# A change to a kernel

A Trainium2 kernel in raw Bass. Each change is traced through the code before it is run; then its result is given, and at the end why.

## The inputs

From the reference program:

~~~python
kernel_name = 'mk_flamingo_gated_d2_seqx_r4_9d2ee8'
~~~

The reference program's inputs, by name, type and shape:

~~~text
x: float32 [4, 512, 256]
ctx_1024: float32 [4, 512, 256]
g_xattn: float32 [2]
g_ffn: float32 [2]
L0_xattn_Wq: float32 [256, 256]
L0_xattn_bq: float32 [256]
L0_xattn_Wk: float32 [256, 256]
L0_xattn_bk: float32 [256]
L0_xattn_Wv: float32 [256, 256]
L0_xattn_bv: float32 [256]
L0_xattn_rel_emb: float32 [16, 249]
L0_ffn_W1: float32 [256, 1024]
L0_ffn_b1: float32 [1024]
L0_ffn_quantum_phases: float32 [1024]
L0_ffn_quantum_weights_real: float32 [1024]
L0_ffn_quantum_weights_imag: float32 [1024]
L0_ffn_W2: float32 [1024, 256]
L0_ffn_b2: float32 [256]
L1_xattn_Wq: float32 [256, 256]
L1_xattn_bq: float32 [256]
L1_xattn_Wk: float32 [256, 256]
L1_xattn_bk: float32 [256]
L1_xattn_Wv: float32 [256, 256]
L1_xattn_bv: float32 [256]
L1_xattn_Wo: float32 [256, 256]
L1_xattn_bo: float32 [256]
L1_ffn_ln_gamma: float32 [256]
L1_ffn_ln_beta: float32 [256]
L1_ffn_mu: float32 [256, 16, 16]
L1_ffn_scale: float32 [1]
L1_ffn_w1: float32 [16, 256, 64]
L1_ffn_b1: float32 [16, 64]
L1_ffn_w2: float32 [16, 64, 256]
L1_ffn_b2: float32 [16, 256]
~~~

## The kernel

This version passes the check below. Parts that the changes do not touch are left out, as marked.

~~~python
from contextlib import ExitStack
import concourse.bass as bass
from concourse import mybir
F32 = mybir.dt.float32
F32R = mybir.dt.float32r
BF16 = mybir.dt.bfloat16
FP16 = mybir.dt.float16
ALU = mybir.AluOpType
ACT = mybir.ActivationFunctionType
AX = mybir.AxisListType
P = 128
B, S, D = 4, 512, 256
H = 16
DH = D // H
TOK = B * S
NT = TOK // P
QT = S // P
KC = D // P
F = 1024
FT = F // P
E_, SL, HID = 16, 16, 64
ES = E_ * SL
# ... lines 23 to 60 left out
            def _(pool):
                for sem in self.sems:
                    pool.sem_clear(sem)
# ... lines 64 to 66 left out
    def sb(self, name, shape, dt=F32):
        return self.ctx.enter_context(self.nc.sbuf_tensor(name, shape, dt))
# ... lines 69 to 80 left out
    chain, sin_in, sin_out, tanh_done = s("ld_chain"), s("ld_sinin"), s("ld_sinout"), s("ld_tanh")
# ... lines 82 to 84 left out
        def sb(name, shape, dt=F32):
            return local.enter_context(nc.sbuf_tensor(name, shape, dt))
# ... lines 87 to 89 left out
        turned = [local.enter_context(nc.psum_tensor(f"turned{i}", [P, 512], F32)) for i in range(4)]
# ... lines 91 to 150 left out
            def _(pool):
                pool.memset(k.ident[:, :], 0.0).then_inc(zeroed, 1)
                pool.memset(antif[:, :], 0.0).then_inc(zeroed, 1)
                pool.memset(k.ones[:, :], 1.0).then_inc(zeroed, 1)
                pool.wait_ge(zeroed, 3)
                pool.affine_select(out=k.ident[:, :], in_=k.ident[:, :], compare_op=ALU.not_equal, fill=1.0,
                                   base=0, pattern=[[-1, P]], channel_multiplier=1).then_inc(diag, 1)
                pool.affine_select(out=antif[:, :], in_=antif[:, :], compare_op=ALU.not_equal, fill=1.0,
                                   base=1 - P, pattern=[[1, P]], channel_multiplier=1).then_inc(diag, 1)
                pool.wait_ge(diag, 2)
                pool.tensor_scalar(k.anti[:, :], antif[:, :], 1.0, 0.0, ALU.mult, ALU.add).then_inc(ident_done, 1)
                pool.tensor_scalar(k.identb[:, :], k.ident[:, :], 1.0, 0.0, ALU.mult, ALU.add).then_inc(ident_done, 1)
                pool.wait_ge(ident_done, 2)
            @block.tensor
            def _(pe):
                pe.wait_ge(diag, 2)
                pe.wait_ge(loaded, LOADS)
                for n in range(4):
                    for ic in range(KC):
                        for oc in range(KC):
                            last = pe.transpose(turned[n][:, ic * D + oc * P:ic * D + oc * P + P],
                                                wraw[:, n, oc, ic * P:ic * P + P], k.ident[:, :])
                    last.then_inc(wt_ready, 1)
# ... lines 174 to 176 left out
                def then(ins):
                    step[0] += 1
                    ins.then_inc(chain, 1)
                    dve.wait_ge(chain, step[0])
# ... lines 181 to 222 left out
    stats, aggr, eps_done, sd_done, rstd_done, normed, turned, taken = map(
        s, ("stats", "aggr", "eps", "sd", "rstd", "normed", "turned", "taken"))
    AHEAD_BANKS = 2 * KC
    with ExitStack() as local:
        def sb(n, shape, dt=F32):
            return local.enter_context(nc.sbuf_tensor(f"{name}_{n}", shape, dt))
        st = sb("st", [P, NT, 6])
# ... lines 230 to 233 left out
        xn = sb("xn", [P, 2, QT, D])
# ... lines 235 to 263 left out
            def _(act):
                act.sem_inc(taken, AHEAD_BANKS)
                if norm:
                    act.wait_ge(eps_done, 1)
                    act.activation(sd[:, :], var[:, :], ACT.Sqrt).then_inc(sd_done, 1)
                with act.Fori(0, B // 2) as i:
                    for e in range(2):
                        for c in range(KC):
                            act.wait_ge(turned, i * 2 * KC + e * KC + c + 1 + AHEAD_BANKS)
                            act.activation(dst[:, c, bass.ds(i * 2 * S + e * S, S)], bank[e][c][:, :],
                                           ACT.Copy).then_inc(taken, 1)
            @block.tensor
            def _(pe):
                pe.sem_inc(turned, AHEAD_BANKS)
                with pe.Fori(0, B // 2) as i:
                    for e in range(2):
                        pe.wait_ge(normed, i * 2 * QT + e * QT + QT)
                        pe.wait_ge(taken, i * 2 * KC + e * KC + KC)
                        for c in range(KC):
                            for j in range(QT):
                                last = pe.transpose(bank[e][c][:, j * P:j * P + P],
                                                    xn[:, e, j, c * P:c * P + P], k.ident[:, :])
                            last.then_inc(turned, 1)
def project_phase(k, layer):
# ... lines 288 to 290 left out
    stored = [s(f"stored{u}") for u in range(2 * KC)]
# ... lines 292 to 294 left out
    scale = (DH ** -0.5, 1.0)
    moving = (k.hT, k.ctxT)
    RING = 2 * KC
    with ExitStack() as local:
        def sb(n, shape, dt=F32):
            return local.enter_context(nc.sbuf_tensor(f"pr{layer}_{n}", shape, dt))
# ... lines 301 to 305 left out
        bank = [local.enter_context(nc.psum_tensor(f"pr{layer}_bank{i}", [P, S], F32)) for i in range(RING)]
        vbank = [local.enter_context(nc.psum_tensor(f"pr{layer}_vbank{i}", [P, D], F32)) for i in range(2)]
# ... lines 308 to 374 left out
            def _(sp):
                for u in range(RING):
                    sp.sem_inc(stored[u], 16)
                with sp.Fori(0, B) as b:
                    for u, (w, c) in enumerate(units):
                        sp.wait_ge(low_done, b * RING + u + 1 + RING)
                        sp.dma_start(k.parts[w].ap()[:, c * P:c * P + P, bass.ds(b * S, S)].rearrange("n p t -> p n t"),
                                     part[:, u, :, :]).then_inc(stored[u], 16)
                for u in range(RING):
                    sp.wait_ge(stored[u], 16 * (B + 1))
def attention_phase(k, layer):
# ... lines 386 to 395 left out
    max_made, max_taken, scores_made, exp_done = map(s, ("maxmade", "maxtaken", "scores", "exp"))
# ... lines 397 to 399 left out
    ones_done = s("ones")
# ... lines 401 to 404 left out
    with ExitStack() as local:
        def sb(n, shape, dt=F32):
            return local.enter_context(nc.sbuf_tensor(f"at{layer}_{n}", shape, dt))
# ... lines 408 to 411 left out
        mx = sb("mx", [P, 2, NT])
# ... lines 413 to 439 left out
        with nc.Block() as block:
# ... lines 441 to 471 left out
            def _(pe):
                pe.sem_inc(pv_done, RING)
                def maxima(i, d, j):
                    buf, b = d // B % STACKS, d % B
                    if b == 0 and j == 0:
                        pe.wait_ge(stack_in[buf], i * (LOADS * 16) + (d // BODY + 1) * LOADS * 16)
                    g, m = divmod(j, MG)
                    if m == 0:
                        pe.wait_ge(max_taken, i * (BODY * MGU) + d * MGU + g + 1)
                    mm = pe.matmul(mbank[g % 2][:, m, :], qs[0:KROWS, buf, b * S + j * P:b * S + j * P + P],
                                   ks[0:KROWS, buf, b * S:b * S + S], start=True, stop=True)
                    if m == MG - 1:
                        mm.then_inc(max_made, 1)
# ... lines 485 to 500 left out
                def values(i, d, kt):
# ... lines 502 to 511 left out
                    for qt in range(QT):
                        pe.matmul(obank[buf][:, qt * 64:qt * 64 + VW], hi(buf, kt, qt), k.v[:, b * QT + kt, h, :],
                                  start=kt == 0 and qt == 0, stop=False, skip_group_check=True)
                        mm = pe.matmul(obank[buf][:, qt * 64:qt * 64 + VLO], remn[:, buf, kt, qt * P:qt * P + P],
                                       k.v[:, b * QT + kt, h, 0:VLO], start=False, stop=kt == QT - 1,
                                       skip_group_check=True)
# ... lines 518 to 528 left out
                def slot(i, c, now, ahead):
# ... lines 530 to 542 left out
            def _(act):
                act.sem_inc(exp_done, 2)
                act.sem_inc(out_taken, 2)
                def exp(i, d, kt):
# ... lines 547 to 561 left out
                def slot(i, c, now, ahead):
# ... lines 563 to 571 left out
            def _(dve):
                dve.sem_inc(max_taken, 2)
                def maxima(i, d, g):
                    dve.wait_ge(max_made, i * (BODY * MGU) + d * MGU + g + 1)
                    buf, t = d // B % 2, d % B * QT + g * MG
                    if biased:
                        dve.memset(tick[:, g:g + 1], 0.0)
                        for m in range(MG):
                            end = (g * MG + m) * P + S
                            last = slab[:, d // B % STACKS, end - 1:end]
                            back = bass.AP(slab, last.offset, [list(last.ap[0]), [-1, S]])
# ... lines 583 to 589 left out
                def negate(a, i, c, buf):
# ... lines 591 to 608 left out
                def slot(i, c, now, ahead):
# ... lines 610 to 619 left out
            def _(pool):
# ... lines 621 to 631 left out
                def remainders(i, d):
                    for kt in range(QT):
                        if not on_dve(d, kt):
                            pool.wait_ge(exp_done, i * (BODY * QT) + d * QT + kt + 1 + 2)
# ... lines 636 to 640 left out
                def slot(i, c, now, ahead):
# ... lines 642 to 649 left out
def combine(k, dve, chain_sem, start, t, out, gate):
    parts = k.oraw[:, t, :, 1:VW].rearrange("p h (n d) -> p h d n", n=3)
    dve.tensor_reduce(k.osum[:, t % 2, :, :], parts, AX.X, ALU.add).then_inc(chain_sem, 1)
    dve.reciprocal(k.orec[:, t % 2, :], k.oraw[:, t, :, 0]).then_inc(chain_sem, 1)
    dve.wait_ge(chain_sem, start + 2)
    rec = k.orec[:, t % 2, :].unsqueeze(2).to_broadcast([P, H, DH])
# ... lines 656 to 658 left out
def residual0_phase(k, a):
    nc = k.nc
    chain, w_in = k.sem("r0_chain"), k.sem("r0_w")
    with nc.Block() as block:
        @block.sync
        def _(sp):
            sp.dma_start(k.w1[:, :, :], a["L0_ffn_W1"].rearrange("(c p) f -> p c f", p=P)).then_inc(w_in, 16)
            sp.dma_start(k.w2[:, :, :], a["L0_ffn_W2"].rearrange("(c p) d -> p c d", p=P)).then_inc(w_in, 16)
            sp.wait_ge(w_in, 32)
        @block.vector
        def _(dve):
            n = 0
            for t in range(NT):
                o = k.o[:, t % 2, :]
                n = combine(k, dve, chain, n, t, o, None)
                dve.wait_ge(chain, n)
                dve.scalar_tensor_tensor(out=k.x[:, t, :], in0=o, scalar=k.gate[:, 0:1], in1=k.x[:, t, :],
                                         op0=ALU.mult, op1=ALU.add)
def residual1_phase(k):
    nc = k.nc
    chain, turned, turned_out, made, added = (k.sem("r1_" + n) for n in ("chain", "turned", "turnedout", "made", "added"))
    with ExitStack() as local:
        oT = local.enter_context(nc.sbuf_tensor("r1_oT", [P, 2, KC, P], F32))
        tb = [local.enter_context(nc.psum_tensor(f"r1_tb{i}", [P, KC, P], F32)) for i in range(2)]
        yb = [local.enter_context(nc.psum_tensor(f"r1_yb{i}", [P, D], F32)) for i in range(2)]
        with nc.Block() as block:
            @block.vector
            def _(dve):
                n = 0
                for t in range(NT + 2):
                    if t < NT:
                        if t >= 2:
                            dve.wait_ge(turned, t - 1)
                        n = combine(k, dve, chain, n, t, k.o[:, t % 2, :], None)
                    if t >= 2:
                        u = t - 2
                        dve.wait_ge(made, u + 1)
                        dve.scalar_tensor_tensor(out=k.x[:, u, :], in0=yb[u % 2][:, :], scalar=k.gate[:, 1:2],
                                                 in1=k.x[:, u, :], op0=ALU.mult, op1=ALU.add).then_inc(added, 1)
            @block.gpsimd
            def _(pool):
                for t in range(NT):
                    pool.wait_ge(added, t + 1)
                    pool.tensor_tensor(k.x[:, t, :], k.x[:, t, :], k.bob[:, :], ALU.add)
            @block.scalar
            def _(act):
                for t in range(NT):
                    act.wait_ge(turned, t + 1)
                    if t >= 2:
                        act.wait_ge(made, t - 1)
                    act.activation(oT[:, t % 2], tb[t % 2][:, :, :], ACT.Copy).then_inc(turned_out, 1)
            @block.tensor
            def _(pe):
                for t in range(NT + 1):
                    if t < NT:
                        pe.wait_ge(chain, 3 * t + 3)
                        if t >= 2:
                            pe.wait_ge(turned_out, t - 1)
                        for c in range(KC):
                            last = pe.transpose(tb[t % 2][:, c, :], k.o[:, t % 2, c * P:c * P + P], k.ident[:, :])
                        last.then_inc(turned, 1)
                    if t >= 1:
                        u = t - 1
                        pe.wait_ge(turned_out, u + 1)
                        if u >= 2:
                            pe.wait_ge(added, u - 1)
                        for c in range(KC):
                            last = pe.matmul(yb[u % 2][:, :], oT[:, u % 2, c, :], k.wt1[:, 3, c, :],
                                             start=c == 0, stop=c == KC - 1)
                        last.then_inc(made, 1)
def ffn_phase(k):
    nc = k.nc
    s = lambda n: k.sem("ff_" + n)
    h_made, turns_done, whole_done, frac_done, sin_done, mixed, act_done, y_made, y_taken = map(
        s, ("hmade", "turns", "whole", "frac", "sin", "mixed", "act", "ymade", "ytaken"))
    with ExitStack() as local:
        def sb(n, shape, dt=F32):
            return local.enter_context(nc.sbuf_tensor("ff_" + n, shape, dt))
        turns, whole, frac, sine, mix, hid = (sb(n, [P, 2, S]) for n in ("turns", "whole", "frac", "sine", "mix", "hid"))
        hb = [local.enter_context(nc.psum_tensor(f"ff_hb{i}", [P, S], F32)) for i in range(4)]
        yb = [local.enter_context(nc.psum_tensor(f"ff_yb{i}", [P, D], F32)) for i in range(QT)]
        with nc.Block() as block:
            @block.tensor
            def _(pe):
                pe.sem_inc(y_made, 2)
                with pe.Fori(0, B) as b:
                    def hidden(f):
                        pe.wait_ge(mixed, b * FT + f + 1)
                        for c in range(KC):
                            last = pe.matmul(hb[f % 4][:, :], k.w1[:, c, f * P:f * P + P],
                                             k.hT[:, c, bass.ds(b * S, S)], start=c == 0, stop=c == KC - 1)
                        last.then_inc(h_made, 1)
                    def second(f):
# ... lines 752 to 754 left out
                        for j in range(QT):
                            last = pe.matmul(yb[j][:, :], hid[:, f % 2, j * P:j * P + P], k.w2[:, f, :],
                                             start=f == 0, stop=f == FT - 1, skip_group_check=True)
                        last.then_inc(y_made, 1)
# ... lines 759 to 765 left out
            def _(act):
                with act.Fori(0, B) as b:
                    def sines(f):
                        act.wait_ge(frac_done, b * FT + f + 1)
                        act.activation(sine[:, f % 2, :], frac[:, f % 2, :], ACT.Sin, scale=SIN_SCALE)\
                            .then_inc(sin_done, 1)
                    def relus(f):
                        act.wait_ge(mixed, b * FT + f + 1 + 4)
                        act.wait_ge(y_made, b * FT + f + 1)
                        act.activation(hid[:, f % 2, :], mix[:, f % 2, :], ACT.Relu, bias=k.b1c[:, f:f + 1])\
                            .then_inc(act_done, 1)
                    for f in range(FT + 2):
                        if f < FT:
                            act.wait_ge(h_made, b * FT + f + 1)
                            act.activation(turns[:, f % 2, :], hb[f % 4][:, :], ACT.Identity,
                                           bias=k.phase[:, f:f + 1], scale=0.1 / TWO_PI).then_inc(turns_done, 1)
# ... lines 782 to 786 left out
            def _(dve):
                dve.sem_inc(mixed, 4)
                dve.sem_inc(y_taken, 1)
                with dve.Fori(0, B) as b:
                    def mixes(f):
# ... lines 792 to 794 left out
                        dve.scalar_tensor_tensor(out=mix[:, f % 2, :], in0=sine[:, f % 2, :],
                                                 scalar=k.coef[:, f:f + 1], in1=hb[f % 4][:, :],
                                                 op0=ALU.mult, op1=ALU.add).then_inc(mixed, 1)
                    for f in range(FT + 1):
                        if f < FT:
                            dve.wait_ge(turns_done, b * FT + f + 1)
                            dve.tensor_scalar(whole[:, f % 2, :], turns[:, f % 2, :], ROUND, ROUND,
                                              ALU.add, ALU.subtract).then_inc(whole_done, 1)
# ... lines 803 to 808 left out
                    for j in range(QT):
                        t = bass.ds(b * QT + j, 1)
                        xt = tile_of(k.x, t)
                        ins = dve.scalar_tensor_tensor(out=xt, in0=yb[j][:, :], scalar=k.gate[:, 2:3], in1=xt,
                                                       op0=ALU.mult, op1=ALU.add)
                        ins.then_inc(y_taken, 1)
            @block.gpsimd
            def _(pool):
                with pool.Fori(0, B) as b:
                    for j in range(QT):
                        pool.wait_ge(y_taken, b * QT + j + 2)
                        t = bass.ds(b * QT + j, 1)
                        xt = tile_of(k.x, t)
                        pool.tensor_tensor(xt, xt, k.b2b[:, :], ALU.add)
# ... lines 823 to 830 stand in the diff
        def sb(n, shape, dt=F32):
            return local.enter_context(nc.sbuf_tensor("mn_" + n, shape, dt))
        st = sb("st", [P, NT, 6])
        mv = sb("mv", [P, NT, 2])
        mv2 = sb("mv2", [P, NT, 2])
        var = sb("var", [P, 2, NT])
        sd = sb("sd", [P, 2, NT])
        rstd = sb("rstd", [P, 2, NT])
        norm2 = sb("norm2", [P, NT])
        norm = sb("norm", [P, NT])
        unit = sb("unit", [P, NT])
        junk = sb("junk", [P, D])
        xu = sb("xu", [P, 2, QT, D])
        sq = sb("sq", [P, KC, ES])
        munorm = sb("munorm", [P, ES])
        murec = sb("murec", [P, ES])
        mub = local.enter_context(nc.psum_tensor("mn_mub", [P, ES], F32))
        bank = [local.enter_context(nc.psum_tensor(f"mn_bank{i}", [P, S], F32)) for i in range(2 * KC)]
        with nc.Block() as block:
            @block.vector
            def _(dve):
                n = [0]
                def then(*instructions):
                    for ins in instructions:
                        n[0] += 1
# ... lines 856 to 862 stand in the diff
                dve.tensor_tensor(sq[:, :, :], k.mu[:, :, :], k.mu[:, :, :], ALU.mult).then_inc(mu_sq, 1)
                for m, (src, mvs) in enumerate(((k.x, mv), (k.xn, mv2))):
                    if m == 1:
                        stats(k.xn, mv2)
# ... lines 867 to 878 stand in the diff
                then(*[dve.tensor_tensor(k.mu[:, c, :], k.mu[:, c, :], murec[:, :], ALU.mult) for c in range(KC)])
                dve.wait_ge(sqrt_out, 4)
                then(dve.tensor_scalar(norm[:, :], norm[:, :], NORM_EPS, None, ALU.max))
                then(dve.reciprocal(unit[:, :], norm[:, :]))
                then(dve.tensor_scalar(unit[:, :], unit[:, :], k.scale[:, 0:1], None, ALU.mult))
                for t in range(NT):
# ... lines 885 to 891 stand in the diff
                for m in range(2):
                    act.wait_ge(sqrt_in, m + 1)
                    act.activation(sd[:, m, :], var[:, m, :], ACT.Sqrt).then_inc(sqrt_out, 1)
                act.wait_ge(mu_sum, 1)
                act.activation(munorm[:, :], mub[:, :], ACT.Sqrt).then_inc(sqrt_out, 1)
                for t in range(NT):
# ... lines 898 to 904 stand in the diff
                for b in range(B):
                    for c in range(KC):
                        act.wait_ge(turned, b * KC + c + 1)
                        act.activation(k.hT[:, c, b * S:b * S + S], bank[(b % 2) * KC + c][:, :], ACT.Copy)\
                            .then_inc(taken, 1)
            @block.tensor
            def _(pe):
                pe.wait_ge(mu_sq, 1)
                for c in range(KC):
                    last = pe.matmul(mub[:, :], k.ones[:, :], sq[:, c, :], start=c == 0, stop=c == KC - 1)
                last.then_inc(mu_sum, 1)
                for b in range(B):
                    pe.wait_ge(unit_done, b * QT + QT)
                    if b >= 2:
                        pe.wait_ge(taken, (b - 1) * KC)
                    for c in range(KC):
                        for j in range(QT):
# ... lines 922 to 931 stand in the diff
                sp.dma_start(k.gamma[:, :], row(a["L1_ffn_ln_gamma"])).then_inc(w_in, 16)
                sp.dma_start(k.beta[:, :], row(a["L1_ffn_ln_beta"])).then_inc(w_in, 16)
def experts_phase(k, a, out):
    nc = k.nc
# ... lines 936 to 947 stand in the diff
        def ps(n, shape, dt=F32):
# ... lines 949 to 1136 stand in the diff
        k.x = k.sb("x", [P, NT, D])
        k.gate = k.sb("gate", [P, 4])
        k.ident = k.sb("ident", [P, P])
        k.identb = k.sb("identb", [P, P], BF16)
        k.anti = k.sb("anti", [P, P], F32R)
        k.ones = k.sb("ones", [P, P])
        k.wt1 = k.sb("wt1", [P, 4, KC, D])
        k.bqk = k.sb("bqk", [P, 2, 2, KC])
        k.bvb = k.sb("bvb", [P, 2, D])
        k.bob = k.sb("bob", [P, D])
        k.b2b = k.sb("b2b", [P, D])
        k.b1c = k.sb("b1c", [P, FT])
        k.phase = k.sb("phase", [P, FT])
        k.coef = k.sb("coef", [P, FT])
        k.scale = k.sb("scale", [P, 1])
        k.b1e = k.sb("b1e", [HID, E_])
        k.ext_dram = nc.dram_tensor("ext_bias", (H, EXT), F32, kind="Internal")
        k.parts = [nc.dram_tensor(f"{w}_parts", (3, D, TOK), BF16, kind="Internal") for w in ("query", "key")]
        k.eo_dram = nc.dram_tensor("expert_out", (B, ES, D), F32, kind="Internal")
        k.ctxT = k.sb("ctxT", [P, KC, TOK])
        with nc.sbuf_tensor("v0", [P, NT, H, VW], BF16) as k.v:
            with nc.sbuf_tensor("hT0", [P, KC, TOK], F32) as k.hT, nc.sbuf_tensor("w0", [P, 3, KC, D], F32) as k.w0:
                with nc.sbuf_tensor("ctxin", [P, NT, D], F32) as k.ctxin:
                    load_phase(k, a)
                    turn_phase(k, "tc", k.ctxin, k.ctxT, False)
                turn_phase(k, "t0", k.x, k.hT, True)
                project_phase(k, 0)
            with nc.sbuf_tensor("oraw0", [P, NT, H, VW], F32) as k.oraw:
                attention_phase(k, 0)
                with nc.sbuf_tensor("o0", [P, 2, D], F32) as k.o, nc.sbuf_tensor("osum0", [P, 2, H, DH], F32) as k.osum, \
                        nc.sbuf_tensor("orec0", [P, 2, H], F32) as k.orec, \
                        nc.sbuf_tensor("w1", [P, KC, F], F32) as k.w1, nc.sbuf_tensor("w2", [P, FT, D], F32) as k.w2, \
                        nc.sbuf_tensor("hT1", [P, KC, TOK], F32) as k.hT:
                    residual0_phase(k, a)
                    turn_phase(k, "t1", k.x, k.hT, True)
                    ffn_phase(k)
        k.clear_sems()
        with nc.sbuf_tensor("v1", [P, NT, H, VW], BF16) as k.v:
            with nc.sbuf_tensor("hT2", [P, KC, TOK], F32) as k.hT:
                turn_phase(k, "t2", k.x, k.hT, True)
                project_phase(k, 1)
            with nc.sbuf_tensor("oraw1", [P, NT, H, VW], F32) as k.oraw:
                attention_phase(k, 1)
# ... lines 1180 to 1186 stand in the diff
            experts_phase(k, a, out)
_OUT = ((B, S, D), "float32")
def kernel(**inputs):
    import numpy as np
    from concourse import bacc
    from concourse.bass_utils import run_bass_kernel_spmd
    nc = bacc.Bacc("TRN2", target_bir_lowering=False, num_devices=1)
    arrays, a = {}, {}
    for name, value in inputs.items():
        array = np.ascontiguousarray(value)
        arrays[f"in_{name}"] = array
        a[name] = nc.dram_tensor(f"in_{name}", array.shape, mybir.dt.from_np(array.dtype), kind="ExternalInput").ap()
# ... lines 1199 to 1202 left out
~~~

## The check

Each version is built for the chip and then run in the instruction-level simulator with its race detector on. The run must end, and the outputs must be finite and agree with the reference within bounds. A version can fail by a data race, a semaphore race, a deadlock, NaN or inf, wrong values, a read of memory that it has not written, or a refusal by the build. The simulator fills memory that was never written with NaN and refuses most reads of bytes that still belong to an earlier tile.

## Change 1, to the kernel above

~~~diff
--- before.py
+++ after.py
@@ -823,8 +823,8 @@
 def norm_phase(k, a):
     nc = k.nc
     s = lambda n: k.sem("mn_" + n)
-    chain, sqrt_in, sqrt_out, scaled, squares, unit_done, turned, taken, done = map(
-        s, ("chain", "sqrtin", "sqrtout", "scaled", "squares", "unit", "turned", "taken", "done"))
+    chain, sqrt_in, sqrt_out, scaled, squares, unit_done, turned, taken = map(
+        s, ("chain", "sqrtin", "sqrtout", "scaled", "squares", "unit", "turned", "taken"))
     mu_sq, mu_sum, mu_done = s("musq"), s("musum"), s("mu")
     xn_at, w_in = s("xnat"), s("w")
     with ExitStack() as local:
@@ -856,7 +856,7 @@
                         ins.then_inc(chain, 1)
                     dve.wait_ge(chain, n[0])
                 def stats(src, mv):
-                    then(*[dve.bn_stats(st[:, t, :], src[:, t, 0:D]) for t in range(NT)])
+                    then(*[dve.bn_stats(st[:, t, :], src[:, t, :]) for t in range(NT)])
                     then(*[dve.bn_aggr(mv[:, t, :], st[:, t, :]) for t in range(NT)])
                 stats(k.x, mv)
                 dve.wait_ge(w_in, 48)
@@ -867,12 +867,12 @@
                     dve.tensor_scalar(var[:, m, :], mvs[:, :, 1], LN_EPS, None, ALU.add).then_inc(sqrt_in, 1)
                     dve.wait_ge(sqrt_out, m + 1)
                     then(dve.reciprocal(rstd[:, m, :], sd[:, m, :]))
-                    then(*[dve.tensor_scalar(k.xn[:, t, 0:D], src[:, t, 0:D], mvs[:, t, 0:1],
+                    then(*[dve.tensor_scalar(k.xn[:, t, :], src[:, t, :], mvs[:, t, 0:1],
                                              rstd[:, m, t:t + 1], ALU.subtract, ALU.mult) for t in range(NT)])
-                then(*[dve.tensor_tensor(k.xn[:, t, 0:D], k.xn[:, t, 0:D], k.gamma[:, :], ALU.mult)
+                then(*[dve.tensor_tensor(k.xn[:, t, :], k.xn[:, t, :], k.gamma[:, :], ALU.mult)
                        for t in range(NT)])
                 for t in range(NT):
-                    dve.tensor_tensor(k.xn[:, t, 0:D], k.xn[:, t, 0:D], k.beta[:, :], ALU.add).then_inc(xn_at, 1)
+                    dve.tensor_tensor(k.xn[:, t, :], k.xn[:, t, :], k.beta[:, :], ALU.add).then_inc(xn_at, 1)
                 dve.wait_ge(sqrt_out, 3)
                 then(dve.tensor_scalar(munorm[:, :], munorm[:, :], NORM_EPS, None, ALU.max))
                 then(dve.reciprocal(murec[:, :], munorm[:, :]))
@@ -885,7 +885,7 @@
                     b, j = divmod(t, QT)
                     if b >= 2 and j == 0:
                         dve.wait_ge(turned, KC * (b - 1))
-                    dve.tensor_scalar(xu[:, b % 2, j, :], k.xn[:, t, 0:D], unit[:, t:t + 1], None, ALU.mult)\
+                    dve.tensor_scalar(xu[:, b % 2, j, :], k.xn[:, t, :], unit[:, t:t + 1], None, ALU.mult)\
                         .then_inc(unit_done, 1)
             @block.scalar
             def _(act):
@@ -898,7 +898,7 @@
                     act.wait_ge(xn_at, t + 1)
                     if t:
                         act.wait_ge(squares, t)
-                    act.activation(junk[:, :], k.xn[:, t, 0:D], ACT.Square, accum_out=norm2[:, t:t + 1])\
+                    act.activation(junk[:, :], k.xn[:, t, :], ACT.Square, accum_out=norm2[:, t:t + 1])\
                         .then_inc(squares, 1)
                 act.wait_ge(squares, NT)
                 act.activation(norm[:, :], norm2[:, :], ACT.Sqrt).then_inc(sqrt_out, 1)
@@ -922,10 +922,6 @@
                             last = pe.transpose(bank[(b % 2) * KC + c][:, j * P:j * P + P],
                                                 xu[:, b % 2, j, c * P:c * P + P], k.ident[:, :])
                         last.then_inc(turned, 1)
-            @block.gpsimd
-            def _(pool):
-                pool.memset(k.xn[:, :, D:D + 1], 1.0).then_inc(done, 1)
-                pool.wait_ge(done, 1)
             @block.sync
             def _(sp):
                 sp.dma_start(k.mu[:, :, :], a["L1_ffn_mu"].rearrange("(c p) e s -> p c (e s)", p=P)).then_inc(w_in, 16)
@@ -936,12 +932,13 @@
     s = lambda n: k.sem("me_" + n)
     EC = ES // P
     EH = E_ // EC
-    lg_made, mx_done, mxT_made, mxT_out, rows_in = map(s, ("logits", "mx", "mxT", "mxTout", "rows"))
-    shifted, disp_done, comb_done = map(s, ("shifted", "disp", "comb"))
-    slot_made, rec_done, slot_norm, slotT_made, slotT_out = map(s, ("slot", "rec", "slotnorm", "slotT", "slotTout"))
-    hid_made, gelu_done, exp_made, exp_out, stored, back = map(s, ("hid", "gelu", "exp", "expout", "stored", "back"))
-    w_in, cst, comb_made, comb_rec, added, out_stored = map(s, ("w", "cst", "combmade", "combrec", "added", "outstored"))
-    so_one = s("soone")
+    lg_made, mx_done, exp_done = map(s, ("logits", "mx", "exp"))
+    disp_turned, disp_out, comb_turned, comb_out = map(s, ("dispT", "dispout", "combT", "combout"))
+    slot_made, slot_norm, slotT_made, slotT_out = map(s, ("slot", "slotnorm", "slotT", "slotTout"))
+    rec_done, sums_done = map(s, ("rec", "sums"))
+    hid_made, gelu_done, out_made, out_copied, stored, back = map(
+        s, ("hid", "gelu", "out", "outcopied", "stored", "back"))
+    w_in, ones_done, comb_made, added, out_stored = map(s, ("w", "ones", "combmade", "added", "outstored"))
     with ExitStack() as local:
         def sb(n, shape, dt=F32):
             return local.enter_context(nc.sbuf_tensor("me_" + n, shape, dt))
@@ -949,188 +946,210 @@
             return local.enter_context(nc.psum_tensor("me_" + n, shape, dt))
         ew1 = sb("ew1", [P, KC, E_, HID])
         ew2 = sb("ew2", [HID + 1, E_, D])
-        mx = sb("mx", [P, B, QT + EC])
-        mxT = sb("mxT", [B * (QT + EC), P])
-        rows = sb("rows", [1, B * (QT + EC), P])
-        ones = sb("ones", [1, P])
-        disp = sb("disp", [P, 2, QT, ES])
+        mxs = sb("mxs", [P, B, EC])
+        mxt = sb("mxt", [P, B, QT])
+        sums = sb("sums", [P, B, EC])
+        sumt = sb("sumt", [P, B, QT])
+        recs = sb("recs", [P, B, EC])
+        rect = sb("rect", [P, B, QT])
+        scale = sb("scale", [P, B, QT])
+        eslot = sb("eslot", [P, EC, S])
+        etok = sb("etok", [P, 2, QT, ES])
+        disp = sb("disp", [P, QT, ES])
         comb = sb("comb", [P, B, EC, S])
-        rec = sb("rec", [P, B, EC])
-        slot = sb("slot", [P, 2, D])
+        slot = sb("slot", [P, EC, D])
         slotT = sb("slotT", [P, KC, E_, B, SL])
         hid = sb("hid", [HID + 1, E_, B * SL])
         eo = sb("eo", [B * SL, E_, D])
-        so = sb("so", [P, B, EC, D + 1])
-        crec = sb("crec", [P, NT])
-        lga = ps("lga", [P, QT, ES])
-        lgb = ps("lgb", [P, EC, S])
-        acc = [ps(f"acc{i}", [P, 512]) for i in range(2)]
-        tp = [ps(f"tp{i}", [P, 512]) for i in range(2)]
-        def logits(pe, b, stop):
-            for j in range(QT):
-                t = b * QT + j
-                for c in range(KC):
-                    pe.matmul(lga[:, j, :], k.hT[:, c, t * P:t * P + P], k.mu[:, c, :],
-                              start=c == 0, stop=stop and c == KC - 1, skip_group_check=True)
-            for e in range(EC):
-                for c in range(KC):
-                    last = pe.matmul(lgb[:, e, :], k.mu[:, c, e * P:e * P + P], k.hT[:, c, b * S:b * S + S],
-                                     start=c == 0, stop=stop and c == KC - 1, skip_group_check=True)
-            return last
+        so = sb("so", [P, EC, B, D])
+        lgs = ps("lgs", [P, EC, S])
+        lgt = ps("lgt", [P, QT, ES])
+        tr = ps("tr", [P, 2, 512])
+        acc = ps("acc", [P, EC, D])
+        tp = ps("tp", [P, KC, EC, P])
+        hb = [tr[:, i, :] for i in range(2)]
+        ob = [lgs[:, 0, :], lgs[:, 1, :]]
+        cb = [tr[:, 0, :], tr[:, 1, :], lgt[:, 0:2, :].rearrange("p a s -> p (a s)"),
+              lgt[:, 2:4, :].rearrange("p a s -> p (a s)")]
         with nc.Block() as block:
             @block.tensor
             def _(pe):
-                for b in range(B):
+                def logits(b):
                     if b:
-                        pe.wait_ge(mx_done, 2 * b)
-                    logits(pe, b, True).then_inc(lg_made, 1)
-                pe.wait_ge(mx_done, 2 * B)
-                pe.transpose(tp[0][0:B * (QT + EC), 0:P], mx[:, :, :].rearrange("p b n -> p (b n)"),
-                             k.ident[:, :]).then_inc(mxT_made, 1)
-                pe.wait_ge(rows_in, 16)
-                pe.wait_ge(cst, 2)
-                for b in range(B):
+                        pe.wait_ge(exp_done, 2 * b - 1)
+                    for e in range(EC):
+                        for c in range(KC):
+                            last = pe.matmul(lgs[:, e, :], k.mu[:, c, e * P:e * P + P], k.hT[:, c, b * S:b * S + S],
+                                             start=c == 0, stop=c == KC - 1)
+                    last.then_inc(lg_made, 1)
                     if b:
-                        pe.wait_ge(disp_done, b)
-                        pe.wait_ge(comb_done, b)
-                    r0 = b * (QT + EC)
+                        pe.wait_ge(exp_done, 2 * b)
                     for j in range(QT):
                         t = b * QT + j
                         for c in range(KC):
-                            pe.matmul(lga[:, j, :], k.hT[:, c, t * P:t * P + P], k.mu[:, c, :],
-                                      start=c == 0, stop=False, skip_group_check=True)
-                        pe.matmul(lga[:, j, :], ones[:, :], rows[:, r0 + QT:r0 + QT + EC, :]
-                                  .rearrange("p n t -> p (n t)"), start=False, stop=True, skip_group_check=True)
+                            last = pe.matmul(lgt[:, j, :], k.hT[:, c, t * P:t * P + P], k.mu[:, c, :],
+                                             start=c == 0, stop=c == KC - 1)
+                    last.then_inc(lg_made, 1)
+                def turn_slots(b):
+                    pe.wait_ge(slot_norm, (b + 1) * EC)
+                    if b:
+                        pe.wait_ge(slotT_out, b)
                     for e in range(EC):
                         for c in range(KC):
-                            pe.matmul(lgb[:, e, :], k.mu[:, c, e * P:e * P + P], k.hT[:, c, b * S:b * S + S],
-                                      start=c == 0, stop=False, skip_group_check=True)
-                        last = pe.matmul(lgb[:, e, :], ones[:, :], rows[:, r0:r0 + QT, :]
-                                         .rearrange("p n t -> p (n t)"), start=False, stop=True,
-                                         skip_group_check=True)
-                    last.then_inc(shifted, 1)
-                    pe.wait_ge(disp_done, b + 1)
+                            last = pe.transpose(tp[:, c, e, :], slot[:, e, c * P:c * P + P], k.ident[:, :])
+                    last.then_inc(slotT_made, 1)
+                logits(0)
+                for b in range(B):
+                    pe.wait_ge(exp_done, 2 * b + 1)
+                    if b:
+                        pe.wait_ge(comb_out, b)
+                    for j in range(QT):
+                        for e in range(EC):
+                            last = pe.transpose(tr[:, j // 2, j % 2 * ES + e * P:j % 2 * ES + e * P + P],
+                                                eslot[:, e, j * P:j * P + P], k.ident[:, :])
+                    last.then_inc(disp_turned, 1)
+                    if b + 1 < B:
+                        logits(b + 1)
+                    if b:
+                        turn_slots(b - 1)
+                    pe.wait_ge(exp_done, 2 * b + 2)
+                    pe.wait_ge(disp_out, b + 1)
                     for e in range(EC):
-                        n = b * EC + e
-                        if n >= 2:
-                            pe.wait_ge(slot_norm, n - 1)
                         for j in range(QT):
-                            last = pe.matmul(acc[e][:, 0:D + 1], disp[:, b % 2, j, e * P:e * P + P],
-                                             k.xn[:, b * QT + j, :], start=j == 0, stop=j == QT - 1)
+                            last = pe.transpose(tr[:, e, j * P:j * P + P], etok[:, b % 2, j, e * P:e * P + P],
+                                                k.ident[:, :])
+                    last.then_inc(comb_turned, 1)
+                    if b:
+                        pe.wait_ge(slot_norm, b * EC)
+                    for e in range(EC):
+                        for j in range(QT):
+                            last = pe.matmul(acc[:, e, :], disp[:, j, e * P:e * P + P], k.xn[:, b * QT + j, :],
+                                             start=j == 0, stop=j == QT - 1)
                         last.then_inc(slot_made, 1)
-                    for e in range(EC):
-                        n = b * EC + e
-                        pe.wait_ge(slot_norm, n + 1)
-                        if n >= 2:
-                            pe.wait_ge(slotT_out, n - 1)
+                turn_slots(B - 1)
+                pe.wait_ge(slotT_out, B)
+                pe.wait_ge(comb_out, B)
+                pe.wait_ge(w_in, 64)
+                pe.wait_ge(ones_done, 1)
+                for e in range(E_ + 2):
+                    if e < E_:
+                        if e >= 2:
+                            pe.wait_ge(gelu_done, e - 1)
                         for c in range(KC):
-                            last = pe.transpose(tp[e][:, c * P:c * P + P], slot[:, e, c * P:c * P + P], k.ident[:, :])
-                        last.then_inc(slotT_made, 1)
-                pe.wait_ge(slotT_out, B * EC)
-                pe.wait_ge(w_in, 64)
-                for e in range(E_):
+                            last = pe.matmul(hb[e % 2][0:HID, 0:B * SL], ew1[:, c, e, :],
+                                             slotT[:, c, e, :, :].rearrange("p b s -> p (b s)"),
+                                             start=c == 0, stop=c == KC - 1)
+                        last.then_inc(hid_made, 1)
                     if e >= 2:
-                        pe.wait_ge(gelu_done, e - 1)
-                    for c in range(KC):
-                        last = pe.matmul(acc[e % 2][0:HID, 0:B * SL], ew1[:, c, e, :],
-                                         slotT[:, c, e, :, :].rearrange("p b s -> p (b s)"),
-                                         start=c == 0, stop=c == KC - 1)
-                    last.then_inc(hid_made, 1)
-                pe.wait_ge(cst, 2)
-                for e in range(E_):
-                    pe.wait_ge(gelu_done, e + 1)
-                    if e >= 2:
-                        pe.wait_ge(exp_out, e - 1)
-                    pe.matmul(tp[e % 2][0:B * SL, 0:D], hid[:, e, :], ew2[:, e, :], start=True, stop=True)\
-                        .then_inc(exp_made, 1)
+                        u = e - 2
+                        pe.wait_ge(gelu_done, u + 1)
+                        if u >= 2:
+                            pe.wait_ge(out_copied, u - 1)
+                        pe.matmul(ob[u % 2][0:B * SL, 0:D], hid[:, u, :], ew2[:, u, :], start=True, stop=True)\
+                            .then_inc(out_made, 1)
                 pe.wait_ge(gelu_done, E_)
-                pe.wait_ge(so_one, 1)
-                pe.wait_ge(back, 16 * B)
+                pe.wait_ge(back, 16 * EC)
                 for t in range(NT):
                     b, j = divmod(t, QT)
-                    if t >= 2:
-                        pe.wait_ge(added, t - 1)
+                    if t >= 4:
+                        pe.wait_ge(added, t - 3)
                     for e in range(EC):
-                        last = pe.matmul(acc[t % 2][:, 0:D + 1], comb[:, b, e, j * P:j * P + P], so[:, b, e, :],
+                        last = pe.matmul(cb[t % 4][:, 0:D], comb[:, b, e, j * P:j * P + P], so[:, e, b, :],
                                          start=e == 0, stop=e == EC - 1)
                     last.then_inc(comb_made, 1)
             @block.vector
             def _(dve):
-                dve.memset(ones[:, :], 1.0).then_inc(cst, 1)
-                dve.memset(hid[HID:HID + 1, :, :], 1.0).then_inc(cst, 1)
+                dve.memset(hid[HID:HID + 1, :, :], 1.0).then_inc(ones_done, 1)
+                def maxima(b):
+                    dve.wait_ge(lg_made, 2 * b + 1)
+                    dve.tensor_reduce(mxs[:, b, :], lgs[:, :, :], AX.X, ALU.max, negate=True).then_inc(mx_done, 1)
+                    dve.wait_ge(lg_made, 2 * b + 2)
+                    dve.tensor_reduce(mxt[:, b, :], lgt[:, :, :], AX.X, ALU.max, negate=True).then_inc(mx_done, 1)
+                maxima(0)
                 for b in range(B):
-                    dve.wait_ge(lg_made, b + 1)
-                    dve.tensor_reduce(mx[:, b, 0:QT], lga[:, :, :], AX.X, ALU.max, negate=True).then_inc(mx_done, 1)
-                    dve.tensor_reduce(mx[:, b, QT:QT + EC], lgb[:, :, :], AX.X, ALU.max, negate=True)\
-                        .then_inc(mx_done, 1)
-                for b in range(B):
+                    dve.wait_ge(disp_turned, b + 1)
+                    if b:
+                        dve.wait_ge(slot_made, b * EC)
+                    dve.tensor_copy(disp[:, :, :].rearrange("p j s -> p (j s)"),
+                                    tr[:, :, :].rearrange("p a s -> p (a s)")).then_inc(disp_out, 1)
+                    dve.reciprocal(recs[:, b, :], sums[:, b, :]).then_inc(rec_done, 1)
+                    if b + 1 < B:
+                        maxima(b + 1)
+                    if b:
+                        dve.wait_ge(slotT_made, b)
+                    dve.wait_ge(rec_done, b + 1)
+                    dve.wait_ge(slot_made, (b + 1) * EC)
                     for e in range(EC):
-                        n = b * EC + e
-                        dve.wait_ge(slot_made, n + 1)
-                        dve.reciprocal(rec[:, b, e:e + 1], acc[e][:, D:D + 1]).then_inc(rec_done, 1)
-                        dve.wait_ge(rec_done, n + 1)
-                        if n >= 2:
-                            dve.wait_ge(slotT_made, n - 1)
-                        dve.tensor_scalar(slot[:, e, :], acc[e][:, 0:D], rec[:, b, e:e + 1], None, ALU.mult)\
+                        dve.tensor_scalar(slot[:, e, :], acc[:, e, :], recs[:, b, e:e + 1], None, ALU.mult)\
                             .then_inc(slot_norm, 1)
+                dve.wait_ge(exp_done, 2 * B)
+                dve.reciprocal(rect[:, :, :], sumt[:, :, :]).then_inc(sums_done, 1)
+                dve.wait_ge(sums_done, 1)
+                dve.tensor_scalar(scale[:, :, :], rect[:, :, :], k.gate[:, 3:4], None, ALU.mult).then_inc(sums_done, 1)
                 for e in range(E_):
-                    dve.wait_ge(exp_made, e + 1)
-                    dve.tensor_copy(eo[:, e, :], tp[e % 2][0:B * SL, 0:D]).then_inc(exp_out, 1)
+                    dve.wait_ge(out_made, e + 1)
+                    dve.tensor_copy(eo[:, e, :], ob[e % 2][0:B * SL, 0:D]).then_inc(out_copied, 1)
+                dve.wait_ge(sums_done, 2)
                 for t in range(NT):
+                    b, j = divmod(t, QT)
                     dve.wait_ge(comb_made, t + 1)
-                    dve.reciprocal(crec[:, t:t + 1], acc[t % 2][:, D:D + 1]).then_inc(comb_rec, 1)
-                    dve.wait_ge(comb_rec, 2 * t + 1)
-                    dve.tensor_scalar(crec[:, t:t + 1], crec[:, t:t + 1], k.gate[:, 3:4], None, ALU.mult)\
-                        .then_inc(comb_rec, 1)
-                    dve.wait_ge(comb_rec, 2 * t + 2)
-                    dve.scalar_tensor_tensor(out=k.x[:, t, :], in0=acc[t % 2][:, 0:D], scalar=crec[:, t:t + 1],
+                    dve.scalar_tensor_tensor(out=k.x[:, t, :], in0=cb[t % 4][:, 0:D], scalar=scale[:, b, j:j + 1],
                                              in1=k.x[:, t, :], op0=ALU.mult, op1=ALU.add).then_inc(added, 1)
             @block.scalar
             def _(act):
-                act.wait_ge(mxT_made, 1)
-                act.activation(mxT[:, :], tp[0][0:B * (QT + EC), 0:P], ACT.Copy).then_inc(mxT_out, 1)
+                def take_slots(b):
+                    act.wait_ge(slotT_made, b + 1)
+                    for c in range(KC):
+                        last = act.activation(slotT[:, c, :, b, :], tp[:, c, :, :].rearrange("p h (e s) -> p (h e) s", s=SL),
+                                              ACT.Copy)
+                    last.then_inc(slotT_out, 1)
                 for b in range(B):
-                    act.wait_ge(shifted, b + 1)
+                    act.wait_ge(mx_done, 2 * b + 1)
+                    if b:
+                        act.wait_ge(disp_turned, b)
+                    for e in range(EC):
+                        last = act.activation(eslot[:, e, :], lgs[:, e, :], ACT.Exp, bias=mxs[:, b, e:e + 1],
+                                              accum_out=sums[:, b, e:e + 1])
+                    last.then_inc(exp_done, 1)
+                    act.wait_ge(mx_done, 2 * b + 2)
                     if b >= 2:
-                        act.wait_ge(slot_made, (b - 1) * EC)
-                    act.activation(disp[:, b % 2, :, :], lga[:, :, :], ACT.Exp).then_inc(disp_done, 1)
-                    act.activation(comb[:, b, :, :], lgb[:, :, :], ACT.Exp).then_inc(comb_done, 1)
-                    for e in range(EC):
-                        act.wait_ge(slotT_made, b * EC + e + 1)
-                        for c in range(KC):
-                            last = act.activation(slotT[:, c, e * EH:e * EH + EH, b, :],
-                                                  tp[e][:, c * P:c * P + P].rearrange("p (e s) -> p e s", e=EH),
-                                                  ACT.Copy)
-                        last.then_inc(slotT_out, 1)
+                        act.wait_ge(comb_turned, b - 1)
+                    for j in range(QT):
+                        last = act.activation(etok[:, b % 2, j, :], lgt[:, j, :], ACT.Exp, bias=mxt[:, b, j:j + 1],
+                                              accum_out=sumt[:, b, j:j + 1])
+                    last.then_inc(exp_done, 1)
+                    if b:
+                        take_slots(b - 1)
+                    act.wait_ge(comb_turned, b + 1)
+                    act.activation(comb[:, b, :, :], tr[:, :, :], ACT.Copy).then_inc(comb_out, 1)
+                take_slots(B - 1)
                 for e in range(E_):
                     act.wait_ge(hid_made, e + 1)
-                    act.activation(hid[0:HID, e, :], acc[e % 2][0:HID, 0:B * SL], ACT.Gelu, bias=k.b1e[:, e:e + 1])\
+                    act.activation(hid[0:HID, e, :], hb[e % 2][0:HID, 0:B * SL], ACT.Gelu, bias=k.b1e[:, e:e + 1])\
                         .then_inc(gelu_done, 1)
-            @block.gpsimd
-            def _(pool):
-                pool.memset(so[:, :, :, D:D + 1], 1.0).then_inc(so_one, 1)
             @block.sync
             def _(sp):
-                sp.dma_start(ew1[:, 0], a["L1_ffn_w1"][:, 0:P, :].rearrange("e p h -> p e h")).then_inc(w_in, 16)
-                sp.dma_start(ew1[:, 1], a["L1_ffn_w1"][:, P:D, :].rearrange("e p h -> p e h")).then_inc(w_in, 16)
+                for c in range(KC):
+                    sp.dma_start(ew1[:, c], a["L1_ffn_w1"][:, c * P:c * P + P, :].rearrange("e p h -> p e h"))\
+                        .then_inc(w_in, 16)
                 sp.dma_start(ew2[0:HID], a["L1_ffn_w2"].rearrange("e h d -> h e d")).then_inc(w_in, 16)
                 sp.dma_start(ew2[HID:HID + 1].rearrange("p e d -> p (e d)"),
                              a["L1_ffn_b2"].rearrange("(a e) d -> a (e d)", a=1)).then_inc(w_in, 16)
-                sp.wait_ge(mxT_out, 1)
-                sp.dma_start(rows[:, :, :].rearrange("p n t -> p (n t)"), mxT[:, :]).then_inc(rows_in, 16)
-                sp.wait_ge(exp_out, E_)
-                for b in range(B):
-                    sp.dma_start(k.eo_dram.ap()[b].rearrange("(e s) d -> s e d", s=SL),
-                                 eo[b * SL:b * SL + SL, :, :]).then_inc(stored, 16)
-                sp.wait_ge(stored, 16 * B)
-                for b in range(B):
-                    sp.dma_start(so[:, b, :, 0:D], k.eo_dram.ap()[b].rearrange("(c p) d -> p c d", p=P))\
+                for c in range(EC):
+                    sp.wait_ge(out_copied, (c + 1) * EH)
+                    for b in range(B):
+                        sp.dma_start(k.eo_dram.ap()[b, c * P:c * P + P, :].rearrange("(e s) d -> s e d", s=SL),
+                                     eo[b * SL:b * SL + SL, c * EH:c * EH + EH, :]).then_inc(stored, 16)
+                for c in range(EC):
+                    sp.wait_ge(stored, 16 * B * (c + 1))
+                    sp.dma_start(so[:, c], k.eo_dram.ap()[:, c * P:c * P + P, :].rearrange("b p d -> p b d"))\
                         .then_inc(back, 16)
-                for t in range(NT):
-                    sp.wait_ge(added, t + 1)
+                for t in range(0, NT, 2):
+                    sp.wait_ge(added, t + 2)
                     b, j = divmod(t, QT)
-                    sp.dma_start(out[b, j * P:j * P + P, :], k.x[:, t, :]).then_inc(out_stored, 16)
-                sp.wait_ge(out_stored, 16 * NT)
+                    sp.dma_start(out[b, j * P:(j + 2) * P, :].rearrange("(t p) d -> p t d", p=P), k.x[:, t:t + 2, :])\
+                        .then_inc(out_stored, 16)
+                sp.wait_ge(out_stored, 16 * NT // 2)
 def flamingo_kernel(nc, a, out):
     with ExitStack() as ctx:
         k = Core(nc, ctx)
@@ -1180,7 +1199,7 @@
                 with nc.sbuf_tensor("o1", [P, 2, D], F32) as k.o, nc.sbuf_tensor("osum1", [P, 2, H, DH], F32) as k.osum, \
                         nc.sbuf_tensor("orec1", [P, 2, H], F32) as k.orec:
                     residual1_phase(k)
-        with nc.sbuf_tensor("xn", [P, NT, D + 1], F32) as k.xn, nc.sbuf_tensor("hT3", [P, KC, TOK], F32) as k.hT, \
+        with nc.sbuf_tensor("xn", [P, NT, D], F32) as k.xn, nc.sbuf_tensor("hT3", [P, KC, TOK], F32) as k.hT, \
                 nc.sbuf_tensor("mu", [P, KC, ES], F32) as k.mu, nc.sbuf_tensor("gamma", [P, D], F32) as k.gamma, \
                 nc.sbuf_tensor("beta", [P, D], F32) as k.beta:
             norm_phase(k, a)
~~~

### Trace

1. Hunks in order.
 - norm_phase: semaphore `done` dropped; `k.xn[:, t, 0:D]` becomes `k.xn[:, t, :]`; the gpsimd memset of column D and its wait go.
 - experts_phase semaphores: new set (`exp_done`, `disp_turned`, `disp_out`, `comb_turned`, `comb_out`, and others).
 - Buffers: `mxs, mxt, sums, sumt, recs, rect, scale, eslot, etok[2], disp, comb, slot, slotT, so`; PSUM `lgs, lgt, tr, acc, tp`, with aliases `hb`, `ob`, `cb`.
 - Engine bodies: dispatch from transposed exp(slot logits), combine from transposed exp(token logits); sums by `accum_out`.
 - Stores and loads split per c; output DMA in pairs of tiles.
 - flamingo_kernel: `xn` is [P, NT, D].

2. norm_phase. With `xn` of width D=256, `:` equals `0:D`. `bn_stats` on 256 elements is unchanged. The only gpsimd user of `done` is gone together with its wait. The old matmul read D+1 columns; the new one reads `k.xn[:, b * QT + j, :]`, 256 columns. Closed.

3. PSUM space. `lgs` is 2*512*4 = 4096 B (2 banks). `lgt` 4*256*4 = 4096 (2). `tr` 2 banks. `acc` 2*256*4 = 2048 (1). `tp` 2*2*128*4 = 2048 (1). Total 8 banks, 16 KiB. It fits exactly, since norm_phase's tensors close with their stack. Each matmul output lies in one bank: `lgs[:, e, :]` 2 KiB, `lgt[:, j, :]` 1 KiB, `acc[:, e, :]` half a bank.

4. SBUF space per partition, experts buffers: ew1 2*16*64*4=8192; ew2 16384; mxs 32, mxt 64, sums 32, sumt 64, recs 32, rect 64, scale 64; eslot 4096; etok 8192; disp 4096; comb 4*2*512*4=16384; slot 2048; slotT 2*16*4*16*4=8192; hid 16*64*4=4096; eo 16384; so 8192. Sum about 96.6 KB. Outer: x 16384, wt1 8192, ctxT 2*2048*4=16384, xn 16384, hT3 16384, mu 2048, gamma and beta 2048, bvb 2048, small ones about 5 KB. About 85 KB. The sum is about 182 KB against roughly 208 KiB (213 KB). The old version had disp 8192, rows 24*128*4=12288, mx, so 8224; it was close to the same size. Closed.

5. Accumulation in shared banks. `acc` holds e=0 and e=1 in one bank. The e=0 group runs j=0..3 with start at j=0 and stop at j=3, then e=1 starts and clears the bits of the bank, not the data. e=0 is complete, so its data stays. `lgt[:, j, :]`: the groups are likewise sequential, c inside j. No `skip_group_check` is needed as no two groups are open at once. Transposes into `tr` and `tp` never accumulate. Closed.

6. PE order for b=0. `logits(0)`: lgs e=0,1, lg_made 1; lgt, lg_made 2. DVE `maxima(0)` waits lg_made≥1, reads lgs; ≥2, reads lgt; mx_done 1, 2. ACT waits mx_done≥1, Exp of lgs into eslot with bias mxs, exp_done 1; mx_done≥2, etok, exp_done 2. PE waits exp_done≥1 and transposes eslot into tr: disp_turned 1. `tr[:, j // 2, j % 2 * ES + e * P ...]` is flat j*256+e*128, which matches `disp[p, j, s]`. Then `logits(1)`: exp_done≥1, writes lgs, lg_made 3; exp_done≥2, writes lgt, lg_made 4.
 Could `lg_made` at lgt collide with an ACT read of another bank? Separate banks, so no.

7. Does PE's rewrite of lgs in logits(1) wait for DVE's read? exp_done≥1 comes after mx_done≥1, which comes from the DVE reduction of lgs. Same for lgt through mx_done≥2. Simultaneous access: ACT reads lgs after mx_done 1 while DVE reads lgt; different banks. In loop b=1: `exp_done` 2*1-1=1 for b+1=1. For logits(2): ≥3, then ≥4. Consistent.

8. DVE b=0: waits disp_turned≥1, copies tr to disp, disp_out 1. That copy reads two banks, a 1024-column source; one instruction reading several PSUM banks is allowed on TRN2 by the Trainium skill's errata page. `recs` = reciprocal of `sums[:, 0, :]`: ordered after disp_turned 1, which PE raised after exp_done≥1, the increment on the e=1 activation. Is the e=0 activation's `sums[:, b, 0]` ordered? ACT is strict FIFO and the increment sits on the last; the passing code uses the same pattern of one increment on the last of several activations (`slotT_out`), and in-order completion of like instructions on one queue covers this. The accumulator output belongs to the instruction that increments. Closed.

9. DVE then `maxima(1)`: lg_made≥3, 4. PE gets there after disp_turned 1 with no dependence on DVE except through ACT's exp_done. mx_done 3, 4. Then DVE waits rec_done≥1, slot_made≥2. PE at b=0: after logits(1), exp_done≥2, disp_out≥1, then comb transposes into tr, comb_turned 1; then slot matmuls read disp (disp_out≥1), slot_made 1, 2. DVE writes slot, slot_norm 1, 2. No cycle.

10. Bank overlap on `acc`: DVE at b=0 waits slot_made≥(b+1)*EC=2, both groups, before reading acc. So no PE write runs in that bank. PE at b=1 waits slot_norm≥2 before writing again. Closed.

11. ACT b=0 after exp_done 2: waits comb_turned≥1, copies tr (2 banks) to comb[:,0], comb_out 1. The output access [P, EC, S] equals the shape of tr. PE b=1: exp_done≥3, comb_out≥1, transposes eslot into tr. Cycle check: exp_done 3 needs ACT at b=1: mx_done≥3, disp_turned≥1. ACT reaches b=1 after comb_out 1. mx_done 3 comes from DVE with lg_made 3. Fine.
 eslot overwrite at b=1 waits disp_turned≥1, the transposes of eslot. Good. etok at b=2 waits comb_turned≥1, buffer 0 as read at b=0. Good.

12. b=1 in full. PE: disp_turned 2; logits(2) waits exp_done≥3, writes lgs, then exp_done≥4. ACT gives exp_done 4 after mx_done≥4 (DVE already). Then `turn_slots(0)`: slot_norm≥2, transposes to tp, slotT_made 1. ACT `take_slots(0)` waits slotT_made≥1. PE to reach that needs exp_done≥4, given before. Then ACT waits comb_turned≥2. PE: exp_done≥4, disp_out≥2. DVE at b=1: disp_turned≥2, slot_made≥2, copy, disp_out 2; recs; maxima(2) waits lg_made≥5, 6, which PE raised before turn_slots. Then slotT_made≥1, slot_made≥4. PE: comb_turned 2, slot_norm≥2, slot_made 3, 4. No cycle. disp rewrite waits slot_made≥b*EC: the matmuls that read disp. slot rewrite waits slotT_made≥b: good.

13. Last trip b=3: no logits; turn_slots(2) waits slot_norm≥6, slotT_out≥2. ACT gives slotT_out 2 at b=2. Then after the loop turn_slots(3): slot_norm≥8, slotT_out≥3; ACT take_slots(2) at b=3 occurred. take_slots(3) gives slotT_out 4 = B. PE waits slotT_out≥4, comb_out≥4. Closed.

14. slotT mapping. tp[:, c, e, :] is [P, 2, 128] viewed "p h (e s) -> p (h e) s". Merging h and e: strides h=128, e=16 with e count 8, so 8*16=128 merges. Source [P,16,16]; destination `slotT[:, c, :, b, :]` is [P,16,16]. The string lists h, (e s) and outputs (h e) s; valid. Slot index h*128+e*16+s equals expert h*8+e. Correct.

15. Expert stage. hb = tr banks; comb_out≥4 frees tr from ACT, and disp_out≥4 was awaited by PE at b=3. ob = lgs banks: last reads are DVE maxima and ACT exp 7, with exp_done≥8 awaited by PE. hid write partitions 0..63 by ACT, row 64 by DVE: ones_done≥1. `hb[e % 2]` reuse at e≥2 waits gelu_done≥e-1, i.e. expert e-2 done. Matmul u waits gelu_done≥u+1; u≥2 waits out_copied≥u-1. Cycle: e=17 → u=15, gelu_done≥16. Fine. ew1 and ew2 need w_in≥64: four DMAs of 16. Slicing `ew1[:, c]` then two more dims matches "p e h".

16. b1e bias applies; the matmul with b2 row uses ones at row 64. `ob[u % 2][0:64, 0:256]` has 64 partitions. Good.

17. Combine PSUM: cb[0], cb[1] are tr banks, cb[2], cb[3] lgt banks. `lgt[:, 0:2, :]` flattened is 512 columns, one bank if lgt starts bank-aligned, as the 2-bank tensors do. Last tr reads: ACT gelu, gelu_done≥16 awaited. t≥4 waits added≥t-3: tile t-4 added. DVE reading one bank while PE writes another. Good.

18. Scale. DVE waits exp_done≥8, reciprocal of all sumt, sums_done 1, then scale, sums_done 2, awaited before use. sums_done is incremented only by DVE, in order with waits. `scale[:, b, j:j + 1]` is the per-token factor. Per-token sum is over 256 slots: softmax over slots. Per-slot sum over S=512 tokens of this batch: dispatch. comb from etok transposed: tr[:, e, j*128..] holds slots e on partitions, tokens free; lhsT = comb[:, b, e, j*P..] gives tokens on output partitions. Unnormalised, scaled by rect at the end. Same mathematics as before. The dispatch lhsT is disp[token, slot]; acc rows are slots; recs is per-slot on partitions. Correct.

19. DMA stage. eo rows b*16+s, expert e. Stores for c wait out_copied≥8(c+1), `eo_dram[b, c*128.., :]` "(e s) d -> s e d" with s=16 gives [16, 8, 256], matching. `stored`: could loading c=0 at stored≥64 be met by increments of c=1's stores? All eight stores are issued on SP before the first load: the c loop issues c=0's four and c=1's four, then the wait for 64.
 The total is 128. `sp.wait_ge(stored, 16 * B * (c + 1))` at c=0 is 64, while eight DMAs may be in flight, each split over engines that finish independently. The Trainium skill's DMA page warns of exactly this: where two DMAs in flight share one semaphore, the wait can pass because a later DMA's early completions fill the count, and completion is not FIFO per issuing engine. Does anything close c=0's stores before c=1's issue? Between them stands only `sp.wait_ge(out_copied, 16)`, a DVE count. Nothing waits on stored at 64 before c=1's stores are issued. So the value 64 can be reached by a mix, such as three c=0 stores and one c=1 store, and the load of `so[:, 0]` from `eo_dram[:, 0:128]` can read rows an unfinished store has yet to write.

20. The old code waited `stored, 16 * B` with exactly B stores outstanding, so its wait was the full total. The passing code's `w_in` and the new `back≥32` and `out_stored≥128` are also full totals: out_stored 8 DMAs *16 = 128. The `wait_ge(stored, 64)` alone is a partial total. The second wait, 128, is a full one.

21. Output: t=0,2,...; added≥t+2, and the AP "(t p) d -> p t d" over 256 rows fits [P,2,D]. Closed.

22. Weighing. Arithmetic, PSUM reuse and the handshakes close. The fault is the partial wait on `stored`, with eight unordered DMAs on one semaphore. Its effect is both a wait that different increments can meet and an unordered DRAM read of `eo_dram`. The wait is met before the load is issued, so the forecast is a semaphore race at that wait, with a DRAM data race as its next form.

Verdict before the run: it fails with a semaphore race (chance of passing: 12 in 100).

### Result

The version failed with a semaphore race.

~~~text
SemaphoreRace: SP (I-12714) waits for semaphore $114 me_stored >= 64, which can be met by SP (I-12704) (incremented it to 16), SP (I-12705) (incremented it to 32), SP (I-12706) (incremented it to 48), SP (I-12707) (incremented it to 64) and also by SP (I-12709) (incremented it to 80), SP (I-12710) (incremented it to 96), SP (I-12711) (incremented it to 112), SP (I-12712) (incremented it to 128): on hardware the wait may pass after either.
~~~

## Trying a fix

Step 19 found it: the `me_stored >= 64` wait (I-12714) counts c=0's stores (I-12704 to I-12707), and c=1's (I-12709 to I-12712) can fill the same count. Each c needs its own semaphore, waited to its full 64; this keeps the early stores the change wanted.

~~~diff
--- before.py
+++ after.py
@@ -937,6 +937,7 @@
     slot_made, slot_norm, slotT_made, slotT_out = map(s, ("slot", "slotnorm", "slotT", "slotTout"))
     rec_done, sums_done = map(s, ("rec", "sums"))
-    hid_made, gelu_done, out_made, out_copied, stored, back = map(
-        s, ("hid", "gelu", "out", "outcopied", "stored", "back"))
+    hid_made, gelu_done, out_made, out_copied, back = map(
+        s, ("hid", "gelu", "out", "outcopied", "back"))
+    stored = [s(f"stored{c}") for c in range(EC)]
     w_in, ones_done, comb_made, added, out_stored = map(s, ("w", "ones", "combmade", "added", "outstored"))
     with ExitStack() as local:
@@ -1140,7 +1141,7 @@
                     for b in range(B):
                         sp.dma_start(k.eo_dram.ap()[b, c * P:c * P + P, :].rearrange("(e s) d -> s e d", s=SL),
-                                     eo[b * SL:b * SL + SL, c * EH:c * EH + EH, :]).then_inc(stored, 16)
+                                     eo[b * SL:b * SL + SL, c * EH:c * EH + EH, :]).then_inc(stored[c], 16)
                 for c in range(EC):
-                    sp.wait_ge(stored, 16 * B * (c + 1))
+                    sp.wait_ge(stored[c], 16 * B)
                     sp.dma_start(so[:, c], k.eo_dram.ap()[:, c * P:c * P + P, :].rearrange("b p d -> p b d"))\
                         .then_inc(back, 16)
~~~

Each `stored[c]` receives four increments of 16 and its wait asks for 64, the full total, so no other store can meet it; each load of `so[:, c]` then follows every store to the rows it reads. The remaining DMA waits, on `w_in`, `back` and `out_stored`, are full totals. One more semaphore is allocated, which is a small risk. A fault hidden behind the first, in PSUM reuse or values, is the larger one. Chance of passing: 86 in 100.

The patched version passed the check.

The pass confirms that the partial wait was the only fault the check met. The patch cures it. "Each c needs its own semaphore" is too strong: one wait for 128 before both loads would also be sound, but would lose the staged loads. The patched version was not run on a chip. It gives up nothing but one more semaphore.

## Why change 1 failed

A wait for less than the total of the DMAs in flight on its semaphore does not show which of them have landed, unless the increments that it does not count are ordered after those that it counts. Nothing orders c=1's stores so: the message reports the race for this wait, and the Trainium skill's DMA page warns of it. Before the change the lines were protected because `16 * B` was the total of all stores issued.

On a chip the load of `so[:, 0]` could read rows of `eo_dram` that an unfinished c=0 store has yet to write (not run). The DMA page records stale reads from two DMAs sharing a semaphore on trn2.

The trace in hindsight. The forecast was right and by the right cause; step 19 decided it. Step 20 correctly separates the full totals (`back` at 32, `out_stored` at 128) from the partial one. One sentence of step 8 is false: "The accumulator output belongs to the instruction that increments" does not hold for `sums[:, b, 0:1]`, which the e=0 activation writes while only the e=1 activation carries `exp_done`. Step 8 also rests on "the passing code uses the same pattern", which the printed `slotT_out` lines show only for plain copies without an accumulator output. The patched version keeps the `eslot` and `sums` lines of the change and passes, which settles that doubt for the simulator only. The DRAM race on `eo_dram` named in step 22 follows from the same wait; the full wait per c in the patched version closes it. Step 14 misquotes its source: `tp[:, c, e, :]` is [P, 128], and the [P, 2, 128] access in the code is `tp[:, c, :, :]`; the mapping it derives holds. In step 7, "In loop b=1" should be trip b=0, which calls `logits(1)`; the counts given there hold.

To carry over. When one DMA completion wait is split into staged waits, check that every increment that a stage's wait does not count is ordered after that wait or after the increments that it counts. Where neither holds, give each stage its own semaphore, issue the later DMAs after the wait, or wait for the full total.
